# A change to a kernel

A Trainium2 kernel in raw Bass. Each change is traced through the code before it is run; then its result is given, and at the end why.

## The inputs

From the reference program:

~~~python
kernel_name = 'mk_seq_preln_d1_jaxref_r4_d938a2'
_drawn_inputs = setup_inputs
def setup_inputs(seed: int=0):
    np.random.seed(seed)
    _w = jnp.asarray
    def _L0_attn_setup():
        import jax, jax.numpy as jnp
        import numpy as np
        H = 1024
        D = H // 4
        key = jax.random.key(seed)
        k1, k2, k3, k4, k5 = jax.random.split(key, 5)
        x = jax.random.normal(k1, (4, 1024, H), dtype=jnp.float32)
        s_in = 1.0 / np.sqrt(H)
        Wqkv = jax.random.normal(k2, (H, 3 * D), dtype=jnp.float32) * s_in
        bqkv = jax.random.normal(k3, (3 * D,), dtype=jnp.float32) * 0.01
        Wo = jax.random.normal(k4, (D, H), dtype=jnp.float32) * (1.0 / np.sqrt(D))
        bo = jax.random.normal(k5, (H,), dtype=jnp.float32) * 0.01
        return {'x': x, 'Wqkv': Wqkv, 'bqkv': bqkv, 'Wo': Wo, 'bo': bo}
    _L0_attn_in = _L0_attn_setup()
    def _L0_ffn_setup():
        import jax, jax.numpy as jnp
        import numpy as np
        HID, INT, LAT, NE, K = (1024, 2048, 512, 8, 2)
        LN_EPS = 1e-05
        def _layernorm(x, gamma, beta):
            mu = jnp.mean(x, axis=-1, keepdims=True)
            var = jnp.var(x, axis=-1, keepdims=True)
            return (x - mu) * jax.lax.rsqrt(var + LN_EPS) * gamma + beta
        key = jax.random.key(seed)
        ks = jax.random.split(key, 8)
        s = lambda d: 1.0 / np.sqrt(d)
        return {'hidden_states': jax.random.normal(ks[0], (4, 512, HID), jnp.float32), 'gate_w': jax.random.normal(ks[1], (HID, NE), jnp.float32) * s(HID), 'up_w': jax.random.normal(ks[2], (HID, INT), jnp.float32) * s(HID), 'down_w': jax.random.normal(ks[3], (INT, HID), jnp.float32) * s(INT), 'fc1_w': jax.random.normal(ks[4], (HID, LAT), jnp.float32) * s(HID), 'fc2_w': jax.random.normal(ks[5], (LAT, HID), jnp.float32) * s(LAT), 'expert_w': jax.random.normal(ks[6], (LAT, LAT), jnp.float32), 'ln_gamma': jnp.ones((HID,), jnp.float32), 'ln_beta': jnp.zeros((HID,), jnp.float32)}
    _L0_ffn_in = _L0_ffn_setup()
    _d = {'L0_attn_x': _L0_attn_in['x'], 'L0_attn_Wqkv': _L0_attn_in['Wqkv'], 'L0_attn_bqkv': _L0_attn_in['bqkv'], 'L0_attn_Wo': _L0_attn_in['Wo'], 'L0_attn_bo': _L0_attn_in['bo'], 'L0_ffn_gate_w': _L0_ffn_in['gate_w'], 'L0_ffn_up_w': _L0_ffn_in['up_w'], 'L0_ffn_down_w': _L0_ffn_in['down_w'], 'L0_ffn_fc1_w': _L0_ffn_in['fc1_w'], 'L0_ffn_fc2_w': _L0_ffn_in['fc2_w'], 'L0_ffn_expert_w': _L0_ffn_in['expert_w'], 'L0_ffn_ln_gamma': _L0_ffn_in['ln_gamma'], 'L0_ffn_ln_beta': _L0_ffn_in['ln_beta']}
    _x0 = _d['L0_attn_x']
    _d['L0_attn_x'] = jax.random.normal(jax.random.fold_in(jax.random.key(seed), 1), (2, 2048, 1024), dtype=_x0.dtype)
    del _x0
    return _d
def setup_inputs(seed=0):
    import zlib
    import numpy as np
    out = dict(_drawn_inputs(seed))
    spreads = {'L0_ffn_ln_gamma': (1.0, 0.2), 'L0_ffn_ln_beta': (0.0, 0.1)}
    factors = {'L0_attn_bqkv': 4.043, 'L0_attn_bo': 5.323}
    for name, (base, spread) in spreads.items():
        noise = np.random.default_rng([zlib.crc32(name.encode()), seed]).standard_normal(out[name].shape)
        drawn = base * np.exp(spread * noise) if base else spread * noise
        out[name] = jnp.asarray(drawn.astype(out[name].dtype))
    for name, factor in factors.items():
        out[name] = (out[name] * factor).astype(out[name].dtype)
    return out
~~~

## The kernel

This version passes the check below. Parts that the changes do not touch are left out, as marked.

~~~python
import concourse.bass as bass
from concourse import mybir
from contextlib import ExitStack
F32 = mybir.dt.float32
F16 = mybir.dt.float16
BF16 = mybir.dt.bfloat16
U32 = mybir.dt.uint32
ALU = mybir.AluOpType
ACT = mybir.ActivationFunctionType
AX = mybir.AxisListType
RMAX = bass.bass_isa.ReduceOp.max
HI, LO = 0, 1
PRODUCTS = ((HI, HI), (HI, LO), (LO, HI))
P = 128
BANK = 512
# ... lines 16 to 18 left out
QKV_SHIFT = 16
UP_SHIFT = 24
LAT_SHIFT = 16
PROB_SHIFT = 15
# ... lines 23 to 25 left out
C_BIAS, C_EXP, C_Y, C_SHARED, C_GATE, C_ROUTED, C_SQUARE = range(7)
# ... lines 27 to 29 left out
class Holder:
    def __init__(self, eng, sem):
        self.eng, self.sem = eng, sem
    def __call__(self, sem, value):
        self.eng.wait_ge(sem, value)
        self.eng.sem_inc(self.sem, 1)
class Steps:
    def __init__(self, eng, sem):
        self.eng, self.sem, self.base, self.n = eng, sem, 0, 0
    def done(self, instruction):
        instruction.then_inc(self.sem, 1)
        self.n += 1
    def wait(self):
        self.eng.wait_ge(self.sem, self.base + self.n)
    def hold(self, held):
        held(self.sem, self.base + self.n)
    def link(self, instruction):
        self.done(instruction)
        self.wait()
    def at(self, base):
        self.base, self.n = base, 0
def first_turn(i):
    return isinstance(i, int) and i == 0
def products(nc, out, lhs, rhs, chunks):
    last = None
    for c in range(chunks):
        for n, (a, b) in enumerate(PRODUCTS):
            last = nc.tensor.matmul(out, lhs(a, c), rhs(b, c), start=(c == 0 and n == 0),
                                    stop=(c == chunks - 1 and n == len(PRODUCTS) - 1))
    return last
# ... lines 60 to 68 left out
class Arena:
# ... lines 70 to 72 left out
    def __call__(self, at, shape, dtype):
# ... lines 74 to 77 left out
        assert at % 4 == 0 and at + n * size <= self.SIZE
        v = self.flat[:, at // 4:(at + n * size) // 4]
        v = v if dtype == F32 else v.bitcast(dtype)
        if len(shape) > 1:
            names = "abcdef"[:len(shape)]
            v = v.rearrange(f"p ({' '.join(names)}) -> p {' '.join(names)}", **dict(zip(names, shape)))
        return v
KB = 1024
AT = dict(
    qkv=0,
# ... lines 88 to 94 stand in the diff
    c_c2=16 * KB, c_eT=32 * KB, c_m32=40 * KB,
)
RING_AT = tuple(n * KB for n in (44, 64, 68, 72, 76, 32, 36, 40))
PAIRS_AT = tuple(n * KB for n in (188, 196, 152, 160, 168))
UNITS_AT = tuple(n * KB for n in (104, 108, 112, 116, 28, 184, 80, 84, 88, 92))
BANK_QK, BANK_V = 0, 4
BANK_S, BANK_O, BANK_Y = 0, 4, 5
BANKS_F, BANKS_U, BANK_G, BANKS_R = (7, 0), (0, 1, 2, 3), 7, (6, 7, 0, 1, 2, 3, 4, 5)
def attention_inputs(nc, ctx, dm, dram, keep):
    TOK, S, H, D, TB, TILES = (dm[n] for n in ("TOK", "S", "H", "D", "TB", "TILES"))
    KC = H // P
    NBLK = TOK // TB
    NQK = 2 * D // P
    assert NQK == TILES and H == 2 * BANK and NBLK % 2 == 0 and NBLK >= 4
    place, scales, consts, graw, amall = (keep[n] for n in ("place", "scales", "consts", "graw", "amall"))
    sb = lambda n, s, d: ctx.enter_context(nc.sbuf_tensor("a_" + n, s, d))
    sem = lambda n: ctx.enter_context(nc.semaphore("a_" + n))
    UP_W, REST_W, ROUNDS = 1024, 512, 4
    STEPS = TILES * ROUNDS
    up_d = rows_view(dram["up_w"], STEPS)
    wo_d, fc2_d, exp_d = (rows_view(dram[n], c * ROUNDS) for n, c in (("Wo", 1), ("fc2_w", 2), ("expert_w", 1)))
# ... lines 116 to 123 left out
    QKV = keep["QKV"]
# ... lines 125 to 132 left out
    wo = place(AT["wo"], [2, D // P, H], F16)
# ... lines 134 to 149 left out
    bank, pV = keep["bank"], keep["psum"][:, BANK_V:BANK_V + TILES, 0:D]
    bias_in, gate_in = sem("bias_in"), sem("gate_in")
    wraw_in = [sem(f"wraw_in{n}") for n in range(4)]
    x_in = [sem(f"x_in{t}") for t in range(TILES)]
# ... lines 154 to 164 left out
    w_squared, v_split, wo_in, wo_hi, wo_split, first_scales = (sem(n) for n in (
        "w_squared", "v_split", "wo_in", "wo_hi", "wo_split", "first_scales"))
    x_d = dram["x"].rearrange("(b t p) h -> b t p h", t=TILES, p=P)
# ... lines 168 to 179 left out
    def load_raw(act, n):
        view, at, _ = rest_of(n)
# ... lines 182 to 184 left out
        hold = Holder(sync, held_sp)
# ... lines 186 to 236 left out
    def act_program(act):
# ... lines 238 to 244 left out
        def hi_tile(b, u, t):
# ... lines 246 to 250 left out
            nc.scalar.activation(hn[:, t % 2, HI, :], x[:, t, :], ACT.Copy).then_inc(hn_hi, 1)
        def evac_tile(b, t):
# ... lines 253 to 255 left out
            for dst in (qk32[:, t % 2, :], qkv_block(kind, HI, c, b)):
                nc.scalar.activation(dst, bank(BANK_QK + t), ACT.Identity, bias=bcol[:, t:t + 1],
                                     scale=2.0 ** -QKV_SHIFT).then_inc(qk_free, 1)
# ... lines 259 to 263 left out
        def wo_parts():
            act.wait_ge(first_scales, 1)
# ... lines 266 to 272 left out
        for c in range(2, 4):
            act.wait_ge(wraw_in[c], 16)
            nc.scalar.activation(wsq[:, w_chunk(c), :], wraw[:, w_chunk(c), :], ACT.Square, scale=0.5,
                                 accum_out=part[:, c:c + 1]).then_inc(w_squared, 1)
# ... lines 277 to 285 left out
        def block_body(b, u, last):
# ... lines 287 to 290 left out
            for t in range(TILES):
# ... lines 292 to 304 left out
                if last and t == 0:
                    act.wait_ge(hn_ready, TILES * (NBLK - 1) + D // P)
                    act.dma_start(wo32, dram["Wo"].rearrange("(c p) n -> p c n", p=P)).then_inc(wo_in, 16)
# ... lines 308 to 311 left out
    def evac_v_block(dve, steps, b):
        dve.wait_ge(v_ready, TILES * b + TILES)
        dve.scalar_tensor_tensor(v32, pV, 2.0 ** -QKV_SHIFT,
                                 brow.rearrange("p (a n) -> p a n", a=1).to_broadcast([P, TILES, D]),
                                 ALU.mult, ALU.add).then_inc(v_free, 1)
        dve.wait_ge(v_free, b + 2)
        rows = v32.rearrange("p t n -> p (t n)")
        steps.link(dve.tensor_scalar(v_block(HI, b), rows, 1.0, None, ALU.mult))
        steps.link(dve.tensor_tensor(v_block(LO, b), rows, v_block(HI, b), ALU.subtract))
    def dve_last(dve, steps):
        evac_v_block(dve, steps, NBLK - 1)
        dve.sem_inc(v_split, 1)
    def v_tiles(pe, b, u, tiles):
        for t in tiles:
            products(nc, pV[:, t, :], lambda a, k: hT[:, u, a, k, t * P:(t + 1) * P],
                     lambda a, k: wq[:, a, k, 2 * D:3 * D], KC).then_inc(v_ready, 1)
# ... lines 328 to 334 stand in the diff
        dve.sem_inc(q32_free, 2)
        steps.link(dve.memset(epsc[:], LN_EPS * 2.0 ** (-2 * LN_SHIFT)))
        steps.done(dve.memset(ones[:], 1.0))
        steps.link(dve.memset(part16[:], 0.0))
        def norm_tile(b, t):
            m, r = mv[:, t % 2, :], rstd[:, t % 2:t % 2 + 1]
            dve.wait_ge(x_in[t], 16 * (b + 1))
            for h in range(2):
                steps.done(dve.bn_stats(stats[:, h, :], x[:, t, h * BANK:(h + 1) * BANK]))
# ... lines 344 to 346 left out
            steps.link(dve.reciprocal(r, std[:]))
            dve.tensor_scalar(x[:, t, :], x[:, t, :], m[:, 0:1], r, ALU.subtract, ALU.mult).then_inc(normed, 1)
# ... lines 349 to 368 left out
        dve.tensor_scalar(bcol[:], bcol[:], consts[:, C_BIAS:C_BIAS + 1], None, ALU.mult).then_inc(bias_scaled, 1)
        dve.tensor_scalar(brow, brow, consts[:, C_BIAS:C_BIAS + 1], None, ALU.mult).then_inc(bias_scaled, 1)
# ... lines 371 to 373 left out
        for k in range(KC):
            dve.wait_ge(w_hi, k + 1)
            dve.scalar_tensor_tensor(wq[:, LO, k, :], wraw[:, k, :], scales[:, S_QKV:S_QKV + 1],
                                     wq[:, HI, k, :], ALU.mult, ALU.subtract).then_inc(w_split, 1)
# ... lines 378 to 380 left out
        for t in range(2, TILES):
            dve.wait_ge(hn_hi, t + 1)
            dve.tensor_tensor(hn[:, t % 2, LO, :], x[:, t, :], hn[:, t % 2, HI, :], ALU.subtract).then_inc(hn_ready, 1)
# ... lines 384 to 405 left out
        def wo_scale():
            dve.wait_ge(am_all, 1)
            root_scale(dve, steps, scales[:, S_WO:S_UP + 1], amall[:, S_WO:S_UP + 1])
            dve.sem_inc(first_scales, 1)
            steps.link(dve.tensor_scalar(tmp[:], consts[:, C_BIAS:C_BIAS + 1], scales[:, S_WO:S_WO + 1], None, ALU.mult))
            steps.link(dve.reciprocal(consts[:, C_Y:C_Y + 1], tmp[:]))
        def wo_lows():
            for c in range(D // P):
                dve.wait_ge(wo_hi, c + 1)
                dve.scalar_tensor_tensor(wo[:, LO, c, :], wo32[:, c, :], scales[:, S_WO:S_WO + 1], wo[:, HI, c, :],
                                         ALU.mult, ALU.subtract).then_inc(wo_split, 1)
# ... lines 417 to 439 left out
    def pe_program(pe):
# ... lines 441 to 472 left out
        def block_body(b, u, last=False):
# ... lines 474 to 489 left out
        block_body(NBLK - 1, 1, last=True)
    programs = Programs(sync_program, pool_program, act_program, dve_program, pe_program)
    programs.pe_last, programs.dve_last = pe_last, dve_last
    programs.v_split, programs.wo_split, programs.first_scales = v_split, wo_split, first_scales
    programs.qk_read = lambda c: (qk_free, 2 * (NQK * NBLK + c + 1))
    programs.most_qk, programs.all_qk = (q32_free, 2 + NQK * (NBLK - 1)), (q32_free, 2 + NQK * NBLK)
    programs.v_read = (v_free, 1 + NBLK)
    return programs
def attention(nc, ctx, dm, dram, keep, inputs, mix):
    TOK, S, H, D, NE = (dm[n] for n in ("TOK", "S", "H", "D", "NE"))
    INT, LAT = dm["INT"], dm["LAT"]
    DC, KCH, SB = D // P, S // P, S // BANK
    R = 2 * P
    PAIRS, PER_BATCH = TOK // R, S // R
# ... lines 504 to 510 stand in the diff
    QKV = keep["QKV"]
    wo = place(AT["wo"], [2, DC, H], F16)
    PT = place(AT["PT"], [2, 2, KCH, R], F16)
    p32 = place(AT["p32"], [S], F32)
    pp = place(AT["pp"], [2, 2, S], F16)
    OT = place(AT["OT"], [2, 2, DC, R], F16)
# ... lines 517 to 525 stand in the diff
    amax = keep["amax"]
    dpiece = sb("dpiece", [P, SQUARES], F32)
    mx = sb("mx", [P, 2, SB], F32)
    nm = sb("nm", [P, 1], F32)
    nb = sb("nb", [P, 2], F32)
    rs = sb("rs", [P, 2, SB], F32)
    tot = sb("tot", [P, 1], F32)
    rinv = sb("rinv", [P, 1], F32)
    rp = sb("rp", [P, 1], F32)
    gs = sb("gs", [P, KC, NE], F32)
# ... lines 536 to 542 stand in the diff
    pt_in = [[sem(f"pt_in{u}{t}") for t in range(2)] for u in range(2)]
    x_in = [sem(f"x_in{n}") for n in range(4)]
    x1_out = keep["x1_out"]
    pv_ready, o_free, o_hi, o_split = keep["pv_ready"], sem("o_free"), sem("o_hi"), sem("o_split")
    y_ready, y_free, x1_ready = sem("y_ready"), sem("y_free"), sem("x1_ready")
    dve_steps = sem("dve_steps")
    w_out, raws_squared = keep["w_out"], keep["raws_squared"]
    held_sp = keep["held_sp"]
    x_d = dram["x"].rearrange("(g t p) h -> g t p h", t=2, p=P)
# ... lines 552 to 635 stand in the diff
        act.sem_inc(s_free, SB)
        act.sem_inc(o_free, 1)
        def prep_scale(q):
            c = S_FC2 if q < LAT // P else S_EXP
            return scales[:, c:c + 1]
        def prep_part(q):
            act.wait_ge(prep_in, 16 * (q + 1))
# ... lines 643 to 673 stand in the diff
        dve.sem_inc(o_split, 1)
        dve.sem_inc(y_free, HALVES)
        col = lambda c: scales[:, c:c + 1]
        def prep_low(q):
            c = S_FC2 if q < LAT // P else S_EXP
            dve.wait_ge(prep_hi, q + 1)
            dve.scalar_tensor_tensor(prep[:, LO, :], prep32, col(c), prep[:, HI, :], ALU.mult, ALU.subtract
                                     ).then_inc(prep_lo, 1)
        def last_bounds():
            dve.wait_ge(raws_squared, SQUARES)
            steps.link(dve.tensor_reduce(amax[:, S_DOWN:S_DOWN + 1], dpiece[:, 0:DOWN_SQ], AX.X, ALU.max))
            dve.tensor_reduce(amax[:, S_FC1:S_FC1 + 1], dpiece[:, DOWN_SQ:], AX.X, ALU.max).then_inc(am_part, 1)
# ... lines 686 to 708 left out
            steps.link(dve.tensor_scalar(con(C_ROUTED), con(C_ROUTED), tmp[:], None, ALU.mult))
            inverse(C_SHARED)
            steps.link(dve.tensor_scalar(con(C_SQUARE), con(C_SHARED), con(C_SHARED), None, ALU.mult))
        def late(n, t):
            if (n, t) == (TILES_FIRST, 0):
                last_bounds()
            elif (n, t) == (TILES_FIRST, 1):
                gate_parts()
            elif (n, t) == (TILES_FIRST + 1, 0):
# ... lines 718 to 809 stand in the diff
    KC, JU, JL, LC = H // P, INT // P, LAT // P, LAT // P
    NBLK, HALVES = TOK // TB, H // BANK
    PAIRS = TOK // (2 * P)
    FUSED = LC * HALVES
    CP, LP = JU // 2, JL // 2
    UP = CP + LP
    HT, HALF = TILES // 2, TB // 2
    RING = len(RING_AT)
    PER_M = CP // 2
    PER_U = 4
    U_SLOTS = PER_U * UP
    SLOTS = U_SLOTS + 7 * PER_M
    KH = KC // 2
    assert HALVES == 2 and TILES == 4 and NE == 8 and JL == 4 and KH * P == BANK
    place, consts, scales, gate, bank, psum = (keep[n] for n in ("place", "consts", "scales", "gate", "bank", "psum"))
    pv_ready, x1_out, gate_split, w_out, raws_squared = (keep[n] for n in (
        "pv_ready", "x1_out", "gate_split", "w_out", "raws_squared"))
    RAW_SQUARES = keep["RAW_SQUARES"]
    sb = lambda n, s, d: ctx.enter_context(nc.sbuf_tensor("c_" + n, s, d))
    sem = lambda n: ctx.enter_context(nc.semaphore("c_" + n))
# ... lines 830 to 854 left out
    p32 = place(AT["c_p32"], [2, 4, HALF], F32)
# ... lines 856 to 895 left out
    x_in = [sem(f"x_in{s}") for s in range(2)]
# ... lines 897 to 912 left out
    x1_d = dram["x1"].rearrange("(b t p) h -> b t p h", t=TILES, p=P)
# ... lines 914 to 918 left out
    FIRST_SLOTS = PLAIN_TILES + JU
# ... lines 920 to 929 left out
    STAGE_OF = [0, 1, 2, 3] * 3 + [4, 0, 1, 2, 3, 4]
    UNIT_OF = [0, 1, 2, 3] * (UP // 2) + [4, 5] * (IN_TIME - UP) + [6, 7, 8, 9]
    assert len(STAGE_OF) == FIRST_PAIRS and len(UNIT_OF) == 2 * FIRST_PAIRS
    earlier = lambda table, n: [k for k in range(n) if table[k] == table[n]]
# ... lines 934 to 943 left out
    slot_of = lambda i, n: use_of(i, n) % RING
    moved_up_to = lambda i, n: 16 * (use_of(i, n) // RING + 1)
    def tile(d, b, t):
        return d[bass.ds(b, 1), t].rearrange("a p h -> (a p) h")
    def turns(eng, body):
        with eng.Fori(1, NBLK - 1) as i:
            body(i, False)
        body(NBLK - 1, True)
# ... lines 952 to 1019 left out
        for a, ready in ((HI, hn_hi), (LO, hn_ready)):
# ... lines 1021 to 1024 left out
    def sync_before(sync):
        for t in range(2):
            sync.dma_start(x0[:, t, :], x1_d[0, t]).then_inc(x_in[t], 16)
    def sync_ahead(sync, n):
        hold = Holder(sync, held_sp)
        if n < TILES:
            for a, ready in ((HI, hn_hi), (LO, hn_ready)):
                hold(ready, n + 1)
                sync.dma_start_transpose(hT[:, a, :, n * P:(n + 1) * P], hn0[:, n % 2, a, :]).then_inc(hT_in[n], 16)
        if n < 2:
            sync.dma_start(x0[:, n, :], x1_d[0, n + 2]).then_inc(x_in[n], 16)
        if n == TILES:
            for t in range(TILES):
                hold(hT_in[t], 32)
            hold(w_out, 16 * (LC + LC // 2))
            hold(raws_squared, RAW_SQUARES)
            sync.dma_start(c2, dram["ws_c"].rearrange("k p (a n) -> p k a n", a=2)).then_inc(c2_in, 16)
            for a in (HI, LO):
                for c in range(LC):
                    sync.dma_start_transpose(eT[:, a, :, c * P:(c + 1) * P], ws_e[c // 2, :, a, c % 2, :]
                                             ).then_inc(e_in, 16)
            for p in range(AT_ONCE // 2):
                load_pair(sync, p)
    def sync_end(sync):
        hold = Holder(sync, held_sp)
        hold(pv_ready, PAIRS)
        for p in range(AT_ONCE // 2, 4):
            load_pair(sync, p)
        for p in range(AT_ONCE // 2):
            hold(part_lo, 2 * p + 2)
            store_own(sync, p)
    def sync_program(sync):
        hold = Holder(sync, held_sp)
# ... lines 1058 to 1071 left out
        def refill(i, n):
# ... lines 1073 to 1075 left out
            ahead, end = n + RING, FIRST_SLOTS if first_turn(i) else SLOTS
# ... lines 1077 to 1080 left out
        def first_body():
            rows(1, 0)
            for p in range(FIRST_PAIRS):
# ... lines 1084 to 1089 left out
                for n in range(4, FIRST_PAIRS):
                    before = earlier(STAGE_OF, n)[-1:]
# ... lines 1092 to 1223 left out
    def act_mid(act, n, t):
        if n < TILES and t == 0:
            sqrt_tile(act, n)
    def act_fuse(act):
        act.sem_inc(f_free, 2)
        act.sem_inc(u_free, 2 * JL)
        act.sem_inc(g_free, 1)
        for m in range(FUSED):
            act.wait_ge(f_ready, m + 1)
            act.wait_ge(f_split, m + 1)
            nc.scalar.activation(m32[:, m % 2, :], bank(BANKS_F[m % 2]), ACT.Copy, scale=2.0 ** -FUSE_SHIFT
                                 ).then_inc(f_free, 1)
            if m >= FUSED - AT_ONCE:
                split_hi(act, m - FUSED + AT_ONCE)
# ... lines 1238 to 1375 left out
    def dve_before(dve):
        steps = Steps(dve, dve_steps)
        dve.sem_inc(f_split, 2)
        dve.sem_inc(own_lo, 2)
        dve.sem_inc(sum_lo, 2)
        dve.sem_inc(lat_split, 2)
        dve.sem_inc(rt_added, R_TILES)
        dve.sem_inc(route_ready, 1)
        steps.link(dve.memset(epsc[:, 0:1], LN_EPS * 2.0 ** (-2 * FF_SHIFT)))
        steps.link(dve.memset(epsc[:, 1:2], LN_EPS))
        assert steps.n == BEFORE
    def dve_mid(dve, n, t):
        steps = Steps(dve, dve_steps)
        if n < TILES:
            steps.at(BEFORE + NORM * n + (NORM // 2) * t)
            if t == 0:
                norm_stats(dve, steps, (x_in[n % 2], 16 * (n // 2 + 1)), x0[:, n % 2, :])
            else:
                norm_rows(dve, steps, n)
            assert steps.n == NORM // 2
    def dve_fuse(dve):
        steps = Steps(dve, dve_steps)
        steps.at(BEFORE + NORM * TILES)
        for m in range(FUSED):
            c, h = m // HALVES, slice(m % HALVES * BANK, (m % HALVES + 1) * BANK)
            dve.wait_ge(f_free, m + 3)
            steps.link(dve.tensor_scalar(wlat[:, c, HI, h], m32[:, m % 2, :], 1.0, None, ALU.mult))
            dve.tensor_tensor(wlat[:, c, LO, h], m32[:, m % 2, :], wlat[:, c, HI, h], ALU.subtract).then_inc(f_split, 1)
            if m >= FUSED - AT_ONCE:
                split_lo(dve, m - FUSED + AT_ONCE)
        assert steps.n == FUSED
    def dve_route(dve, steps, i):
        hold = Holder(dve, held_dve)
# ... lines 1409 to 1419 left out
        steps = Steps(dve, dve_steps)
# ... lines 1421 to 1584 left out
    def pe_fuse(pe):
        pe.wait_ge(e_in, 16 * 2 * LC)
        pe.wait_ge(c2_in, 16)
        for m in range(FUSED):
            c, h = m // HALVES, slice(m % HALVES * BANK, (m % HALVES + 1) * BANK)
            pe.wait_ge(f_free, m + 1)
            products(nc, bank(BANKS_F[m % 2]), lambda a, k: eT[:, a, k, c * P:(c + 1) * P],
                     lambda a, k: c2[:, k, a, h], LC).then_inc(f_ready, 1)
    def pe_gate(pe, i):
        if first_turn(i):
            for t in range(TILES):
                pe.wait_ge(hT_in[t], 32)
            pe.wait_ge(gate_split, 1)
            pe.wait_ge(f_free, 2 + FUSED)
        else:
            pe.wait_ge(hS_in, 32 * TILES * i)
            pe.wait_ge(rt_added, R_TILES * i + 2)
        def rows_of(t):
            if first_turn(i):
                return [(k, lambda a, k=k: hT[:, a, k, t * P:(t + 1) * P]) for k in range(KC)]
            cols = slice(t % HT * P, (t % HT + 1) * P)
            parts = ((Y1, 0), (G11, 0), (G22, KH)) if t < HT else ((G11, 0), (G21, KH))
            return [(k + at, lambda a, s=s, k=k: hS[:, a, s, k, cols]) for s, at in parts for k in range(KH)]
        for t in range(TILES):
            rows = rows_of(t)
            for n, (k, lhs) in enumerate(rows):
                nc.tensor.matmul(pG[:, t, :], lhs(HI), gate[:, k, :], start=(n == 0), stop=False)
                mm = nc.tensor.matmul(pG[:, t, 0:NE], lhs(LO), gate[:, k, 0:NE], start=False, stop=(n == len(rows) - 1))
        mm.then_inc(g_ready, 1)
# ... lines 1614 to 1700 left out
    programs.sync_before, programs.sync_ahead, programs.sync_end = sync_before, sync_ahead, sync_end
    programs.act_mid, programs.act_fuse = act_mid, act_fuse
    programs.dve_before, programs.dve_mid, programs.dve_fuse = dve_before, dve_mid, dve_fuse
    programs.pe_fuse, programs.pe_gate = pe_fuse, pe_gate
    return programs
def program(nc, x, Wqkv, bqkv, Wo, bo, gate_w, up_w, down_w, fc1_w, fc2_w, expert_w, ln_gamma, ln_beta, out):
    B, S, H = x.shape
    D, INT, LAT, NE = Wo.shape[0], up_w.shape[1], fc1_w.shape[1], gate_w.shape[1]
    TOK = B * S
    dm = dict(TOK=TOK, S=S, H=H, D=D, INT=INT, LAT=LAT, NE=NE, TB=BANK, TILES=BANK // P)
    dram = dict(
# ... lines 1712 to 1714 left out
        x1=nc.dram_tensor("x1", [TOK, H], F32).ap(),
# ... lines 1716 to 1720 left out
    with ExitStack() as ctx:
        sb = lambda n, s, d: ctx.enter_context(nc.sbuf_tensor(n, s, d))
        sem = lambda n: ctx.enter_context(nc.semaphore(n))
        arena = sb("arena", [P, Arena.SIZE // 4], F32)
        place = Arena(arena)
        psum = ctx.enter_context(nc.psum_tensor("psum", [P, 8, BANK], F32))
# ... lines 1727 to 1734 left out
        inputs = attention_inputs(nc, ctx, dm, dram, keep)
        mix = mixture(nc, ctx, dm, dram, keep)
# ... lines 1737 to 1778 left out
~~~

## The check

Each version is built for the chip and then run in the instruction-level simulator with its race detector on. The run must end, and the outputs must be finite and agree with the reference within bounds. A version can fail by a data race, a semaphore race, a deadlock, NaN or inf, wrong values, a read of memory that it has not written, or a refusal by the build. The simulator fills memory that was never written with NaN and refuses most reads of bytes that still belong to an earlier tile.

## Change 1, to the kernel above

~~~diff
--- before.py
+++ after.py
@@ -88,7 +88,7 @@
     wraw=0, wsq=24 * KB,
     wq=96 * KB, hT=120 * KB, x=152 * KB, hn=168 * KB, v32=184 * KB, qk32=188 * KB, raw=192 * KB,
     OT=96 * KB, o32=100 * KB, xr=104 * KB, PT=120 * KB, pp=152 * KB, p32=168 * KB, wo=176 * KB, bo=184 * KB,
-    wst=188 * KB, wsp=196 * KB,
+    sq32=188 * KB, prep32=196 * KB, prep=200 * KB,
     c_hT=0, c_x0=16 * KB, c_hn0=24 * KB, c_hS=0, c_wlat=48 * KB, c_lat=80 * KB, c_hn=88 * KB, c_x=96 * KB, c_acc=104 * KB,
     c_rS=120 * KB, c_p32=168 * KB, c_gamma=176 * KB, c_beta=180 * KB, c_a32=184 * KB, c_r32=188 * KB,
     c_s32=(200 * KB, 184 * KB), c_xres=(28 * KB, 196 * KB),
@@ -328,7 +328,7 @@
     def pe_last(pe, t):
         if t == 0:
             pe.wait_ge(v_free, NBLK)
-        v_tiles(pe, NBLK - 1, 1, range(2 * t, 2 * t + 2))
+        v_tiles(pe, NBLK - 1, 1, ((0, 1), (2,), (3,))[t])
     def dve_program(dve):
         steps = Steps(dve, dve_steps)
         hold = Holder(dve, held_dve)
@@ -504,7 +504,10 @@
     HALVES = H // BANK
     KC = H // P
     AHEAD, TILES_FIRST = 6, dm["TILES"]
-    assert PAIRS % 2 == 0 and PAIRS - AHEAD >= PER_BATCH + 2 and DC == 2 and HALVES == 2
+    SCORES, PV_LAG, OUT_LAG = 2 * PAIRS, 3, 5
+    MID = SCORES - 2 * AHEAD
+    SQ_FROM, PREP_FROM = 4, 6
+    assert PAIRS % 2 == 0 and MID >= 2 * PER_BATCH + PV_LAG and DC == 2 and HALVES == 2
     place, scales, consts, graw, gate, amall = (keep[n] for n in ("place", "scales", "consts", "graw", "gate", "amall"))
     sb = lambda n, s, d: ctx.enter_context(nc.sbuf_tensor("b_" + n, s, d))
     sem = lambda n: ctx.enter_context(nc.semaphore("b_" + n))
@@ -517,9 +520,9 @@
     o32 = place(AT["o32"], [DC, R], F32)
     xr = place(AT["xr"], [4, H], F32)
     bo = place(AT["bo"], [H], F32)
-    sq32 = place(AT["wst"], [H], F32)
-    prep32 = place(AT["wst"] + 4 * H, [H], F32)
-    prep = place(AT["wsp"], [2, H], F16)
+    sq32 = place(AT["sq32"], [2, H], F32)
+    prep32 = place(AT["prep32"], [H], F32)
+    prep = place(AT["prep"], [2, H], F16)
     DOWN_SQ, FC1_SQ = 16, 4
     PREPS, SQUARES = LAT // P + LAT // (2 * P), DOWN_SQ + FC1_SQ
     assert SQUARES == keep["RAW_SQUARES"]
@@ -536,7 +539,8 @@
     tmp = sb("tmp", [P, 1], F32)
     bank = keep["bank"]
     pO = bank(BANK_O).rearrange("p (d r) -> p d r", d=DC)
-    bo_in, sq_in, prep_in, prep_hi, prep_lo = (sem(n) for n in ("bo_in", "sq_in", "prep_in", "prep_hi", "prep_lo"))
+    bo_in, prep_in, prep_hi, prep_lo = (sem(n) for n in ("bo_in", "prep_in", "prep_hi", "prep_lo"))
+    sq_in = [sem(f"sq_in{n}") for n in range(2)]
     am_part, am_all = keep["am_part"], keep["am_all"]
     s_ready, s_free, nb_ready = sem("s_ready"), keep["s_free"], sem("nb_ready")
     p_hi, p_free = sem("p_hi"), sem("p_free")
@@ -552,84 +556,53 @@
     x1_d = dram["x1"].rearrange("(g t p) h -> g t p h", t=2, p=P)
     def tile(d, g, t):
         return d[bass.ds(g, 1), t].rearrange("a p h -> (a p) h")
-    def turns(eng, body, mid_first=None, after_first=None, after_second=None, before=None, mid=None, ahead=None,
-              between=None, end=None, unrolled=False):
-        nothing = lambda *_: None
-        body(0, 0, True, False, False, mid_first or nothing)
-        (after_first or nothing)()
-        body(1, 1, True, True, False, nothing)
-        (after_second or nothing)()
-        if unrolled:
-            for g in range(2, PAIRS - AHEAD):
-                body(g, g % 2, True, True, True, nothing)
-        else:
-            with eng.Fori(1, (PAIRS - AHEAD) // 2) as gg:
-                for u in range(2):
-                    body(gg * 2 + u, u, True, True, True, nothing)
-        (before or nothing)()
-        for n in range(AHEAD):
-            body(PAIRS - AHEAD + n, n % 2, True, True, True, lambda t: (mid or nothing)(n, t))
-            (ahead or nothing)(n)
-        (between or nothing)()
-        body(PAIRS, 0, False, True, True, nothing)
-        (end or nothing)()
-        body(PAIRS + 1, 1, False, False, True, nothing)
+    def turns(step, fuse, end):
+        for s in range(SCORES):
+            step(s)
+        fuse()
+        for s in range(SCORES, SCORES + PV_LAG):
+            step(s)
+        end()
+        for s in range(SCORES + PV_LAG, SCORES + OUT_LAG):
+            step(s)
     def sync_program(sync):
         hold = Holder(sync, held_sp)
-        def after_first():
-            hold(inputs.v_split, 1)
-            sync.dma_start(bo, dram["bo"].rearrange("(a n) -> a n", a=1).to_broadcast([P, H])).then_inc(bo_in, 16)
         for n in range(4):
             sync.sem_inc(x1_out[n], 16)
-        def body(g, u, score, pv, out, mid):
-            for t in range(2):
-                last, this = 2 * (1 - u) + t, 2 * u + t
-                if score and out and t == 0:
+        def step(s):
+            g, t, v, r = s // 2, s % 2, s - PV_LAG, s - OUT_LAG
+            if s == MID:
+                mix.sync_before(sync)
+            if s < SCORES:
+                if t == 0 and g >= 2:
                     hold(pv_ready, g - 1)
-                if score:
-                    for a, ready, n in ((HI, p_hi, 1), (LO, p_free, 2)):
-                        hold(ready, 2 * g + t + n)
-                        sync.dma_start_transpose(PT[:, u, a, :, t * P:(t + 1) * P], pp[:, t, a, :]
-                                                 ).then_inc(pt_in[u][t], 16)
-                if pv:
-                    hold(x1_out[last], 16 * ((g + 1) // 2))
-                    sync.dma_start(xr[:, last, :], tile(x_d, g - 1, t)).then_inc(x_in[last], 16)
-                if out:
-                    hold(x1_ready, 2 * g + t - 3)
-                    sync.dma_start(tile(x1_d, g - 2, t), xr[:, this, :]).then_inc(x1_out[this], 16)
-        turns(sync, body, after_first=after_first, before=lambda: mix.sync_before(sync),
-              ahead=lambda n: mix.sync_ahead(sync, n),
-              end=lambda: mix.sync_end(sync))
+                for a, ready, n in ((HI, p_hi, 1), (LO, p_free, 2)):
+                    hold(ready, s + n)
+                    sync.dma_start_transpose(PT[:, g % 2, a, :, t * P:(t + 1) * P], pp[:, t, a, :]
+                                             ).then_inc(pt_in[g % 2][t], 16)
+            if r >= 0:
+                hold(x1_ready, r + 1)
+                sync.dma_start(tile(x1_d, r // 2, r % 2), xr[:, r % 4, :]).then_inc(x1_out[r % 4], 16)
+            if 0 <= v < SCORES:
+                hold(x1_out[v % 4], 16 * (v // 4 + 1))
+                sync.dma_start(xr[:, v % 4, :], tile(x_d, v // 2, v % 2)).then_inc(x_in[v % 4], 16)
+            if s == PV_LAG:
+                hold(inputs.v_split, 1)
+                sync.dma_start(bo, dram["bo"].rearrange("(a n) -> a n", a=1).to_broadcast([P, H])).then_inc(bo_in, 16)
+            if MID <= s < SCORES and t == 1:
+                mix.sync_ahead(sync, (s - MID) // 2)
+        turns(step, lambda: None, lambda: mix.sync_end(sync))
         for n in range(4):
             hold(x1_out[n], 16 * (PAIRS // 2 + 1))
     down_d, fc1_d = rows_view(dram["down_w"], DOWN_SQ), rows_view(dram["fc1_w"], FC1_SQ)
     fc2_d = dram["fc2_w"].rearrange("(k p) n -> k p n", p=P)
     exp_d = dram["expert_w"].rearrange("(j c p) n -> j p c n", c=2, p=P)
-    slot_of = lambda g, t: 2 * (g - 2) + t
+    prep_at = lambda s: (s - PREP_FROM) // 2 if PREP_FROM <= s < PREP_FROM + 2 * PREPS and (s - PREP_FROM) % 2 == 0 else None
     def pool_program(pool):
-        def load_square(q):
-            pool.dma_start(sq32, down_d[:, q, :] if q < DOWN_SQ else fc1_d[:, q - DOWN_SQ, :]).then_inc(sq_in, 16)
-        def load_prep(q):
-            if q < LAT // P:
-                pool.dma_start(prep32, fc2_d[q]).then_inc(prep_in, 16)
-            else:
-                pool.dma_start(prep32.rearrange("p (c n) -> p c n", n=LAT), exp_d[q - LAT // P]).then_inc(prep_in, 16)
-        def store_prep(q):
+        for q in range(PREPS):
             dst = dram["ws_c"][q] if q < LAT // P else dram["ws_e"][q - LAT // P]
+            pool.wait_ge(prep_lo, q + 1)
             pool.dma_start(dst.rearrange("p (h n) -> p h n", h=2), prep).then_inc(w_out, 16)
-        pool.wait_ge(*inputs.all_qk)
-        pool.wait_ge(inputs.first_scales, 1)
-        load_square(0)
-        load_prep(0)
-        for q in range(SQUARES):
-            pool.wait_ge(raws_squared, q + 1)
-            if q < SQUARES - 1:
-                load_square(q + 1)
-            if q < PREPS:
-                pool.wait_ge(prep_lo, q + 1)
-                store_prep(q)
-                if q < PREPS - 1:
-                    load_prep(q + 1)
         pool.wait_ge(am_part, 2)
         pool.partition_all_reduce(keep["amall"][:, S_DOWN:S_FC1 + 1], amax[:, S_DOWN:S_FC1 + 1], P, RMAX).then_inc(am_all, 1)
     def act_program(act):
@@ -643,31 +616,53 @@
             if q:
                 act.wait_ge(w_out, 16 * q)
             nc.scalar.activation(prep[:, HI, :], prep32, ACT.Copy, scale=prep_scale(q)).then_inc(prep_hi, 1)
+        def load_prep(q):
+            if q < LAT // P:
+                act.dma_start(prep32, fc2_d[q]).then_inc(prep_in, 16)
+            else:
+                act.dma_start(prep32.rearrange("p (c n) -> p c n", n=LAT), exp_d[q - LAT // P]).then_inc(prep_in, 16)
+        def load_square(q):
+            act.dma_start(sq32[:, q % 2, :], down_d[:, q, :] if q < DOWN_SQ else fc1_d[:, q - DOWN_SQ, :]
+                          ).then_inc(sq_in[q % 2], 16)
         def square(q):
-            act.wait_ge(sq_in, 16 * (q + 1))
-            nc.scalar.activation(sq32, sq32, ACT.Square, accum_out=dpiece[:, q:q + 1]).then_inc(raws_squared, 1)
-        def body(g, u, score, pv, out, mid):
-            for t in range(2):
-                if score:
-                    act.wait_ge(nb_ready, 2 * g + t + 1)
-                    act.wait_ge(p_free, 2 * g + t + 1)
-                    for j in range(SB):
-                        nc.scalar.activation(p32[:, j * BANK:(j + 1) * BANK], bank(BANK_S + j), ACT.Exp,
-                                             bias=nb[:, t:t + 1], scale=consts[:, C_EXP:C_EXP + 1],
-                                             accum_out=rs[:, t, j:j + 1]).then_inc(s_free, 1)
-                    mid(t)
-                    q = slot_of(g, t)
-                    if 0 <= q < PREPS:
-                        prep_part(q)
-                    if 0 <= q < SQUARES:
-                        square(q)
-            if pv:
-                act.wait_ge(pv_ready, g)
-                act.wait_ge(o_split, g)
+            act.wait_ge(sq_in[q % 2], 16 * (q // 2 + 1))
+            nc.scalar.activation(sq32[:, q % 2, :], sq32[:, q % 2, :], ACT.Square, accum_out=dpiece[:, q:q + 1]
+                                 ).then_inc(raws_squared, 1)
+        def step(s):
+            g, t, v = s // 2, s % 2, s - PV_LAG
+            if s < SCORES:
+                act.wait_ge(nb_ready, s + 1)
+                act.wait_ge(p_free, s + 1)
+                for j in range(SB):
+                    nc.scalar.activation(p32[:, j * BANK:(j + 1) * BANK], bank(BANK_S + j), ACT.Exp,
+                                         bias=nb[:, t:t + 1], scale=consts[:, C_EXP:C_EXP + 1],
+                                         accum_out=rs[:, t, j:j + 1]).then_inc(s_free, 1)
+                if s >= MID:
+                    mix.act_mid(act, (s - MID) // 2, t)
+                if s == 2:
+                    act.wait_ge(*inputs.all_qk)
+                    for q in range(2):
+                        load_square(q)
+                    load_prep(0)
+                if prep_at(s) is not None:
+                    prep_part(prep_at(s))
+                elif prep_at(s - 1) is not None and prep_at(s - 1) < PREPS - 1:
+                    act.wait_ge(prep_lo, prep_at(s - 1) + 1)
+                    load_prep(prep_at(s - 1) + 1)
+                q = s - SQ_FROM
+                if 0 <= q < SQUARES:
+                    square(q)
+                    if q + 2 < SQUARES:
+                        act.wait_ge(raws_squared, q + 1)
+                        load_square(q + 2)
+            if v > 0 and v % 2 == 1:
+                p = v // 2
+                act.wait_ge(pv_ready, p + 1)
+                act.wait_ge(o_split, p + 1)
                 nc.scalar.activation(o32, pO, ACT.Copy, scale=2.0 ** -PROB_SHIFT).then_inc(o_free, 1)
-                act.wait_ge(o_free, g + 1)
-                nc.scalar.activation(OT[:, 1 - u, HI, :, :], o32, ACT.Copy).then_inc(o_hi, 1)
-        turns(act, body, mid=lambda n, t: mix.act_mid(act, n, t), between=lambda: mix.act_fuse(act), unrolled=True)
+                act.wait_ge(o_free, p + 2)
+                nc.scalar.activation(OT[:, p % 2, HI, :, :], o32, ACT.Copy).then_inc(o_hi, 1)
+        turns(step, lambda: mix.act_fuse(act), lambda: None)
     def dve_program(dve):
         steps = Steps(dve, dve_steps)
         dve.sem_inc(p_free, 1)
@@ -718,92 +713,99 @@
                 last_scales()
             elif (n, t) == (TILES_FIRST + 1, 1):
                 last_consts()
-        def body(g, u, score, pv, out, mid):
-            for t in range(2):
-                if score:
-                    for j in range(SB):
-                        dve.wait_ge(s_ready, (2 * g + t) * SB + j + 1)
-                        steps.done(dve.tensor_reduce(mx[:, t, j:j + 1], bank(BANK_S + j), AX.X, ALU.max))
-                    steps.wait()
-                    steps.link(dve.tensor_reduce(nm[:], mx[:, t, :], AX.X, ALU.max, negate=True))
-                    dve.tensor_scalar(nb[:, t:t + 1], nm[:], consts[:, C_EXP:C_EXP + 1], None, ALU.mult
-                                      ).then_inc(nb_ready, 1)
-                    mid(t)
-                    dve.wait_ge(s_free, (2 * g + t + 2) * SB)
-                    steps.link(dve.tensor_reduce(tot[:], rs[:, t, :], AX.X, ALU.add))
-                    steps.link(dve.reciprocal(rinv[:], tot[:]))
-                    steps.link(dve.tensor_scalar(rp[:], rinv[:], 2.0 ** PROB_SHIFT, None, ALU.mult))
-                    if not first_turn(g):
-                        dve.wait_ge(pt_in[1 - u][t], 32 * ((g + 1) // 2))
-                    dve.tensor_scalar(pp[:, t, HI, :], p32, rp[:], None, ALU.mult).then_inc(p_hi, 1)
-                    dve.wait_ge(p_hi, 2 * g + t + 1)
-                    dve.scalar_tensor_tensor(pp[:, t, LO, :], p32, rp[:], pp[:, t, HI, :],
-                                             ALU.mult, ALU.subtract).then_inc(p_free, 1)
-                    if 0 <= slot_of(g, t) < PREPS:
-                        prep_low(slot_of(g, t))
-                if out:
-                    row = xr[:, 2 * u + t, :]
-                    dve.wait_ge(x_in[2 * u + t], 16 * (g // 2))
-                    for h in range(HALVES):
-                        half = xr[:, 2 * u + t, h * BANK:(h + 1) * BANK]
-                        dve.wait_ge(y_ready, 4 * g + 2 * t + h - 7)
-                        dve.scalar_tensor_tensor(half, bank(BANK_Y + h), consts[:, C_Y:C_Y + 1], half,
-                                                 ALU.mult, ALU.add).then_inc(y_free, 1)
-                    dve.wait_ge(y_free, 4 * g + 2 * t - 4)
-                    dve.tensor_tensor(row, row, bo, ALU.add).then_inc(x1_ready, 1)
-            if pv:
-                dve.wait_ge(o_hi, g)
-                dve.tensor_tensor(OT[:, 1 - u, LO, :, :], o32, OT[:, 1 - u, HI, :, :], ALU.subtract
+        def step(s):
+            g, t, v, r = s // 2, s % 2, s - PV_LAG, s - OUT_LAG
+            if s == MID:
+                mix.dve_before(dve)
+            if s < SCORES:
+                for j in range(SB):
+                    dve.wait_ge(s_ready, s * SB + j + 1)
+                    steps.done(dve.tensor_reduce(mx[:, t, j:j + 1], bank(BANK_S + j), AX.X, ALU.max))
+                steps.wait()
+                steps.link(dve.tensor_reduce(nm[:], mx[:, t, :], AX.X, ALU.max, negate=True))
+                dve.tensor_scalar(nb[:, t:t + 1], nm[:], consts[:, C_EXP:C_EXP + 1], None, ALU.mult
+                                  ).then_inc(nb_ready, 1)
+                if s == 2:
+                    inputs.dve_last(dve, steps)
+                if s >= MID:
+                    mix.dve_mid(dve, (s - MID) // 2, t)
+                    late((s - MID) // 2, t)
+                dve.wait_ge(s_free, (s + 2) * SB)
+                steps.link(dve.tensor_reduce(tot[:], rs[:, t, :], AX.X, ALU.add))
+                steps.link(dve.reciprocal(rinv[:], tot[:]))
+                steps.link(dve.tensor_scalar(rp[:], rinv[:], 2.0 ** PROB_SHIFT, None, ALU.mult))
+                if g:
+                    dve.wait_ge(pt_in[1 - g % 2][t], 32 * ((g + 1) // 2))
+                dve.tensor_scalar(pp[:, t, HI, :], p32, rp[:], None, ALU.mult).then_inc(p_hi, 1)
+                dve.wait_ge(p_hi, s + 1)
+                dve.scalar_tensor_tensor(pp[:, t, LO, :], p32, rp[:], pp[:, t, HI, :],
+                                         ALU.mult, ALU.subtract).then_inc(p_free, 1)
+                if prep_at(s) is not None:
+                    prep_low(prep_at(s))
+            if r >= 0:
+                dve.wait_ge(x_in[r % 4], 16 * (r // 4 + 1))
+                for h in range(HALVES):
+                    half = xr[:, r % 4, h * BANK:(h + 1) * BANK]
+                    dve.wait_ge(y_ready, HALVES * r + h + 1)
+                    dve.scalar_tensor_tensor(half, bank(BANK_Y + h), consts[:, C_Y:C_Y + 1], half,
+                                             ALU.mult, ALU.add).then_inc(y_free, 1)
+            if v > 0 and v % 2 == 1:
+                p = v // 2
+                dve.wait_ge(o_hi, p + 1)
+                dve.tensor_tensor(OT[:, p % 2, LO, :, :], o32, OT[:, p % 2, HI, :, :], ALU.subtract
                                   ).then_inc(o_split, 1)
-        def mid(n, t):
-            mix.dve_mid(dve, n, t)
-            late(n, t)
-        turns(dve, body, after_first=lambda: inputs.dve_last(dve, steps), after_second=lambda: dve.wait_ge(bo_in, 16),
-              before=lambda: mix.dve_before(dve), mid=mid, between=lambda: mix.dve_fuse(dve), unrolled=True)
+            if r >= 0:
+                row = xr[:, r % 4, :]
+                if r == 0:
+                    dve.wait_ge(bo_in, 16)
+                dve.wait_ge(y_free, HALVES * (r + 2))
+                dve.tensor_tensor(row, row, bo, ALU.add).then_inc(x1_ready, 1)
+        turns(step, lambda: mix.dve_fuse(dve), lambda: None)
     def pe_program(pe):
         pe.wait_ge(*inputs.most_qk)
         def scores_of(kind, a, c, batch, col, n):
             return QKV[:, bass.ds(batch, 1), bass.ds(kind * (4 * S) + (2 * a + c) * S + col, n)].rearrange(
                 "p a n -> p (a n)")
-        def body(g, u, score, pv, out, mid):
-            for t in range(2):
-                if score:
-                    for j in range(SB):
-                        if first_turn(g) and t == 0:
-                            pe.wait_ge(*inputs.qk_read(j))
-                        pe.wait_ge(s_free, (2 * g + t) * SB + j + 1)
-                        products(nc, bank(BANK_S + j),
-                                 lambda a, c: scores_of(0, a, c, g // PER_BATCH, (g % PER_BATCH) * R + t * P, P),
-                                 lambda a, c: scores_of(1, a, c, g // PER_BATCH, j * BANK, BANK), DC
-                                 ).then_inc(s_ready, 1)
-                    mid(t)
-                if out:
-                    pe.wait_ge(inputs.wo_split, DC)
-                    pe.wait_ge(o_split, g)
-                    for h in range(HALVES):
-                        pe.wait_ge(y_free, 4 * g + 2 * t + h - 7)
-                        products(nc, bank(BANK_Y + h), lambda a, c: OT[:, u, a, c, t * P:(t + 1) * P],
-                                 lambda a, c: wo[:, a, c, h * BANK:(h + 1) * BANK], DC).then_inc(y_ready, 1)
-                if pv:
-                    if t == 0:
-                        for n in range(2):
-                            pe.wait_ge(pt_in[1 - u][n], 32 * ((g + 1) // 2))
-                        if not out:
-                            pe.wait_ge(*inputs.v_read)
-                        pe.wait_ge(o_free, g)
-                    batch = (g - 1) // PER_BATCH
-                    last = products(nc, pO[:, t, :],
-                                    lambda a, c: QKV[:, bass.ds(batch, 1),
-                                                     8 * S + a * KCH * D + c * D + t * P:
-                                                     8 * S + a * KCH * D + c * D + (t + 1) * P].rearrange(
-                                                         "p a n -> p (a n)"),
-                                    lambda a, c: PT[:, 1 - u, a, c, :], KCH)
-                    if t == DC - 1:
-                        last.then_inc(pv_ready, 1)
-        def after_first():
-            pe.wait_ge(*inputs.all_qk)
-        turns(pe, body, mid_first=lambda t: inputs.pe_last(pe, t), after_first=after_first,
-              between=lambda: mix.pe_fuse(pe), end=lambda: mix.pe_gate(pe, 0), unrolled=True)
+        def step(s):
+            g, t, v, r = s // 2, s % 2, s - PV_LAG, s - OUT_LAG
+            if s == 2:
+                pe.wait_ge(*inputs.all_qk)
+            if s < SCORES:
+                batch = g // PER_BATCH
+                for j in range(SB):
+                    if s == 0:
+                        pe.wait_ge(*inputs.qk_read(j))
+                    pe.wait_ge(s_free, s * SB + j + 1)
+                    products(nc, bank(BANK_S + j),
+                             lambda a, c: scores_of(0, a, c, batch, (g % PER_BATCH) * R + t * P, P),
+                             lambda a, c: scores_of(1, a, c, batch, j * BANK, BANK), DC).then_inc(s_ready, 1)
+                if s < 3:
+                    inputs.pe_last(pe, s)
+            if r >= 0:
+                p = r // 2
+                pe.wait_ge(inputs.wo_split, DC)
+                pe.wait_ge(o_split, p + 2)
+                for h in range(HALVES):
+                    pe.wait_ge(y_free, HALVES * r + h + 1)
+                    products(nc, bank(BANK_Y + h), lambda a, c: OT[:, p % 2, a, c, r % 2 * P:(r % 2 + 1) * P],
+                             lambda a, c: wo[:, a, c, h * BANK:(h + 1) * BANK], DC).then_inc(y_ready, 1)
+            if 0 <= v < SCORES:
+                p, d = v // 2, v % 2
+                if d == 0:
+                    for n in range(2):
+                        pe.wait_ge(pt_in[p % 2][n], 32 * (p // 2 + 1))
+                    if v == 0:
+                        pe.wait_ge(*inputs.v_read)
+                    pe.wait_ge(o_free, p + 1)
+                batch = p // PER_BATCH
+                last = products(nc, pO[:, d, :],
+                                lambda a, c: QKV[:, bass.ds(batch, 1),
+                                                 8 * S + a * KCH * D + c * D + d * P:
+                                                 8 * S + a * KCH * D + c * D + (d + 1) * P].rearrange("p a n -> p (a n)"),
+                                lambda a, c: PT[:, p % 2, a, c, :], KCH)
+                if d == DC - 1:
+                    last.then_inc(pv_ready, 1)
+        turns(step, lambda: mix.pe_fuse(pe), lambda: mix.pe_gate(pe, 0))
     return Programs(sync_program, pool_program, act_program, dve_program, pe_program)
 def mixture(nc, ctx, dm, dram, keep):
     TOK, S, H, TB, TILES, INT, LAT, NE = (dm[n] for n in ("TOK", "S", "H", "TB", "TILES", "INT", "LAT", "NE"))
~~~

### Trace

1. Hunks in order.
- AT: `wst`, `wsp` become `sq32=188K`, `prep32=196K`, `prep=200K`.
- `pe_last`: V tiles split (0,1),(2),(3) over three calls.
- Constants: SCORES=32, PV_LAG=3, OUT_LAG=5, MID=20, SQ_FROM=4, PREP_FROM=6.
- Placements: `sq32` becomes two slots of 4 KB, `sq_in` two semaphores.
- `turns`: flat steps 0..36, fuse after step 31, `end` after step 34.
- Sync: PT transposes, xr stores and loads, bo load, mixture hooks.
- Pool: only the prep stores and the all-reduce; its square and prep loads go to ACT's queue.
- ACT: exp, squares, prep, OT evacuation per step.
- DVE: softmax, `dve_last` at s=2, y, OT low, bo add.
- PE: scores, output, PV per step.

2. Placement. sq32 covers 188–196K, prep32 196–200K, prep 200–204K. Do the inputs' qk32 (188K) and raw (192K) still have readers? ACT issues the first loads at s=2 after `act.wait_ge(*inputs.all_qk)`, which covers DVE's reads of qk32. Pool's removed wait on `first_scales` has a substitute in `wo_parts`: `act.wait_ge(first_scales, 1)`. Its call site and the raw readers are left out; the printed chain goes from `am_all` to `first_scales`. On the far side, `load_pair` at 188K and 196K comes at s=29 after `hold(w_out, 96)` and `hold(raws_squared, 20)`, which cover both sq32 slots and the prep buffers.

3. Squares. `square(q)` runs at s=q+4: q=0 waits sq_in[0]>=16, q=1 sq_in[1]>=16, q=2 sq_in[0]>=32, q=19 sq_in[1]>=160. Each reload q+2 follows `act.wait_ge(raws_squared, q + 1)`, so one transfer per semaphore is in flight. The last is at s=23; `last_bounds` waits for 20 at s=28. These counts agree.

4. Prep. q=0..5 at s=6,8,..,16. At s=7 ACT waits prep_lo>=1 and loads q=1; at s=17 the condition 5<5 stops it. `prep_part(q)` waits w_out>=16q, which Pool's store q-1 supplies after prep_lo. DVE's `prep_low` waits prep_hi. Six stores give 96, the value sync holds for. No cycle.

5. `dve_last` at s=2. Does it wait on something behind itself? It needs all v_ready; PE issues tile 3 after scores 2, which need exps of s=1 only. It ends before p_hi for s=2, so PT slot 1 (136–152K, over hT slot 1) is written after PE's reads. xr (104K, over wq) is first loaded at sync step 3, after p_hi>=4, hence after v_ready. bo over v32 waits for v_split. PV at s=3 waits v_read=9. All closed.

6. xr ring. At step s the load is v=s-3 with `hold(x1_out[v % 4], 16 * (v // 4 + 1))`. For v=4, 32 needs store 0, issued at s=5; the load is at s=7. For v=31, 128 needs store 27, issued at s=32; the load is at s=34. The final hold is 144 = 16 initial plus eight stores. x_in waits are 16*(r//4+1), correct. Mixture's x1 read at s=20 is after x1_out[0]>=80 and the others >=64, so tiles 0..3 have landed. Its x0 and hn0 overwrite batch 0's K, last read at score 15; sync has seen p_free>=21.

7. PT, PV and OT. Sync at t=0, g>=2 holds pv_ready>=g-1; pair g-2 finishes at PE step 2g, which needs nothing from sync step 2g. PE waits pt_in 32*(p//2+1), matching two DMAs per tile per use. o_free starts at 1, so p+1 means pair p-1 is evacuated. OT[p%2] is written at s=2p+4 after pv_ready p+1; PE's output reads of pair p-2 ended at s=2p+2, and the Trainium skill states that matmuls complete in program order. PE's output r=2p at s=2p+5 waits o_split>=p+2, produced at s=2p+4. y_free: bank Y+h needs 2r+h+1, exactly the previous row's evacuation. DVE's final row wait, 2(r+2), also matches. The two pO groups share bank 4, but the first is complete when the second clears bits, and data stays.

8. Transition at the fuse. The mixture uses `BANKS_F = (7, 0)`. PE order is step 31 and then `pe_fuse`; m=0 writes bank 7 and m=1 writes bank 0 after `pe.wait_ge(f_free, m + 1)`, that is f_free>=2. Bank 0 was last read by ACT's exp s=31, j=0. What orders that read before the m=1 matmul?
- f_free reaches 2 by `act.sem_inc(f_free, 2)` at the top of `act_fuse`, a bare increment attached to no ACT instruction.
- Old order: body g=15 ran its exps, then the pair-14 evacuation with `act.wait_ge(o_free, g + 1)`, a completion wait on a later activation of the same FIFO. ACT could not reach the increment until the exps were done.
- New order at s=31: v=28, so `v > 0 and v % 2 == 1` is false and no evacuation follows. `act_mid(5, 1)` does nothing because n=5 is not below TILES. q=27 is past SQUARES; prep is over. The four exps are followed at once by the increment.
The Trainium skill's PSUM page says a sequencer-only increment can fire while earlier engine instructions are in flight, and is no completion signal.

9. Could PE have another wait that covers that exp? Its last s_free wait is 31*4+j+1, at most 128 = 4 initial plus exps 0..30; the s=31, j=0 exp makes 129. Output r=26 needs y_free from DVE step 30. PV v=28 waits pt_in of pair 14 (s=28, 29) and o_free>=15, evacuated at s=30. e_in and c2_in come from sync step 29. f_free>=2 does not include the m=0 evacuation, which makes 3. None follows exp 31. DVE's maximum reads of bank 0 are covered, since nb_ready precedes the exp; the exp's own read is not.

10. Is a bare increment treated as ordering elsewhere in this code? ACT primes `s_free` by `act.sem_inc(s_free, SB)` after evacuating banks 0–3, yet PE also waits `inputs.qk_read(j)` at s=0; likewise v_read beside o_free. The handovers are backed by completion waits, and here the completion wait disappeared with the schedule. In time, twelve matmuls into bank 7 come first, so a numeric collision is unlikely; the matter is an absent order.

11. Remaining: `sync_end` holds pv_ready 16, met by PE step 34, which needs nothing from sync after the load at step 31 and its transposes. part_lo comes from the fuse. wlat (48–64K) is written after f_free and so after all scores. No deadlock appears.

12. Weighing: counts, rings and overlays close. The one open access is PE's m=1 write to bank 0 against ACT's exp read of s=31, j=0, unordered on every schedule because no semaphore links them. The forecast is a data race on PSUM; the doubt is whether the detector credits the bare increment with ACT's earlier completions.

Verdict before the run: it fails with a data race (chance of passing: 33 in 100).

### Result

The version failed with a data race.

~~~text
PsumBankConflict: PSUM bank conflict (core 0): PE WRITE(psum) and the earlier Activation READ(psum) both use PSUM bank 0, partitions 0-31, and nothing orders them: the earlier instruction is Activation instruction #398 and engine PE is only synchronized with Activation instructions through #397.
Prior Instruction I-4155 : ACT Activation wait:S[b_p_free]>=32 out=[dt.float32@arena_set+43008:[[52224, 128], [1, 512]], dt.float32@b_rs_set+4:[[8, 128], [1, 1]]] in=[dt.float32@psum_set:[[4096, 128], [1, 512]], dt.float32@b_nb_set+1:[[2, 128], [1, 1]], dt.float32@consts_set+1:[[8, 128], [1, 1]], 0] func=ActivationFunctionType.Exp  update:S[s_free]++1
Current Instruction I-12376 :  PE Matmult wait:S[c_f_free]>=2 out=[dt.float32@psum_set:[[4096, 128], [1, 512]]] in=[dt.float16@arena_set+8704:[[104448, 128], [1, 512]], dt.float16@arena_set+16384:[[104448, 128], [1, 128]]] start_tensor_calc=True stop_tensor_calc=False tile_size=(128, 128) tile_position=(0, 0) 
~~~

## Trying a fix

Steps 8 and 9 already found this fault: Activation #398 (I-4155, bank 0) is step 31's j=0 exp, I-12376 is the m=1 product on `c_f_free` >= 2, and PE's knowledge stops at #397. The repair must complete all four exps before `act_fuse` increments `f_free`.

~~~diff
--- before.py
+++ after.py
@@ -663,5 +663,8 @@
                 act.wait_ge(o_free, p + 2)
                 nc.scalar.activation(OT[:, p % 2, HI, :, :], o32, ACT.Copy).then_inc(o_hi, 1)
-        turns(step, lambda: mix.act_fuse(act), lambda: None)
+        def fuse():
+            act.wait_ge(s_free, (SCORES + 1) * SB)
+            mix.act_fuse(act)
+        turns(step, fuse, lambda: None)
     def dve_program(dve):
         steps = Steps(dve, dve_steps)
~~~

The wait asks for 4 primed counts plus 32 * 4 exp completions, 132, the value DVE already awaits at s=31. ACT then passes it before the `f_free` and `u_free` increments, so banks 0 to 3 are handed over complete. PE's last scores need no later ACT work, so no cycle arises. The remaining risk is a hidden fault after the fuse, where PV of pair 14 now finishes later and left-out lines cannot be checked. Chance of passing: 83 in 100.

The patched version deadlocked.

~~~text
DeadlockException: Deadlock detected!
simulate(): machine quiescent with 19 timeline(s) still parked — deadlock:
  core 0 I-12866: parked on SemWait { wait: SyncWait { sync_type: semaphore, id: 168, ant_name: Some("c_part_lo"), wait_mode: sem_ge_imm, wait_value: Some(5), wait_reg: None }, receive_overhead_ns: 12 }
  core 0 I-2943: parked on SemWait { wait: SyncWait { sync_type: semaphore, id: 168, ant_name: Some("c_part_lo"), wait_mode: sem_ge_imm, wait_value: Some(6), wait_reg: None }, receive_overhead_ns: 35 }
  core 0 I-2944: parked on DeviceAcquire { device: Engine { engine: Pool, component: WAIT_STAGE }, role: OTHER, parts: DeviceParts { mask: 65535, mode: 0 } }
  core 0 I-2946: parked on DeviceAcquire { device: Engine { engine: Pool, component: WAIT_STAGE }, role: OTHER, parts: DeviceParts { mask: 65535, mode: 0 } }
[cut]
~~~

### A second try, on top of the first

The first fault is gone; one that it hid now shows. The message, cut after four of 19 parked timelines, has `c_part_lo` waited at 5 and 6, past the fuse's splits; those two are likely victims. At s=36, v = 36 - 3 = 33 is positive and odd, so `if v > 0 and v % 2 == 1` admits p=16. ACT waits `pv_ready` >= 17, but PE, bounded by `0 <= v < SCORES`, signals 16 times. DVE waits `o_hi` >= 17, which ACT gives 16 times, and so never reaches the add for r=31. Neither engine reaches its mixture program. The change set this off with that test in the ACT and DVE steps; both need the upper bound that PE and sync have. Step 11's "No deadlock appears" missed it.

~~~diff
--- before.py
+++ after.py
@@ -656,5 +656,5 @@
                         act.wait_ge(raws_squared, q + 1)
                         load_square(q + 2)
-            if v > 0 and v % 2 == 1:
+            if 0 < v < SCORES and v % 2 == 1:
                 p = v // 2
                 act.wait_ge(pv_ready, p + 1)
@@ -753,5 +753,5 @@
                     dve.scalar_tensor_tensor(half, bank(BANK_Y + h), consts[:, C_Y:C_Y + 1], half,
                                              ALU.mult, ALU.add).then_inc(y_free, 1)
-            if v > 0 and v % 2 == 1:
+            if 0 < v < SCORES and v % 2 == 1:
                 p = v // 2
                 dve.wait_ge(o_hi, p + 1)
~~~

Both engines now evacuate exactly pairs 0 to 15, the last at s=34, matching sixteen `pv_ready` signals. DVE then finishes r=31, the thirty-second `x1_ready` lets the last store go, and ACT and DVE enter the mixture. Totals such as `o_free` 17, `o_split` 17 and `x1_out` 144 agree. The mixture's own waits are unchanged, so the remaining doubt is an overlay or ordering fault in left-out lines that has not yet been reached. Chance of passing: 90 in 100.

The patched version passed the check.

The run confirms that the second patch ends the deadlock; the run after the first patch had already got past the race. The printed part of the deadlock message does not show the waits of ACT and DVE at s=36; they come from the code. The `SCORES` bounds were not tested apart, and the patched version was not run on a chip. The patch cures both faults. Its wait holds `act_fuse`, and with it PE's m=0 product into bank 7, until all four exps complete, which that product does not need. "The repair must complete all four exps" is too strong: for the reported pair a PE wait on s_free>=129 would do. "past the fuse's splits" guesses at `AT_ONCE`, left out.

## Why change 1 failed

The deciding rule, that a bare sequencer increment with no completion wait or drain before it does not signal completion of earlier engine work, rests on the Trainium skill's PSUM page. The old schedule was protected by `act.wait_ge(o_free, g + 1)` before the increment, near the end of its body g=15.

The second fault has its own rule: a guard whose index can pass the last item must bound it above as well as below, or the step can wait for a count that nobody will supply. The old bodies had this bound in their `pv` flag.

On a chip the missing order is real, and a collision would raise an error. Whether the accesses would meet is not run: after PE's last score matmul, output and PV matmuls and twelve fuse matmuls into bank 7 come before the write, so overlap is likely rare.

The trace in hindsight. Steps 8 and 9 decided the first fault and named the exact pair. The message settles step 12's doubt: the bare increment is not credited with the uncompleted exp.

Step 11 is false in "No deadlock appears", as the run after the first patch showed; the race had stopped the earlier run before step 36. For the same reason step 12's "counts, rings and overlays close" is false of the counts.

Step 2 rests partly on left-out lines for the raw readers.

To carry over. When a schedule is reordered, check that each bare semaphore increment which hands memory over still follows a completion wait on the engine's earlier accesses to that memory or an explicit drain of that engine, or that another wait orders them. Run the drain steps to see whether any guard lets its index pass the last item.
